# A change to a kernel

A Trainium2 kernel in Tile for eight cores. Each change is traced through the code before it is run; then its result is given, and at the end why.

## The inputs

From the reference program:

~~~python
kernel_name = 'mk_hybrid_d1_jaxref_r8_dc054c'
~~~

The reference program's inputs, by name, type and shape, before any split over the cores:

~~~text
L0_attn_a_x: bfloat16 [1, 2048, 128]
L0_attn_a_Wq: bfloat16 [128, 128]
L0_attn_a_Wk: bfloat16 [128, 128]
L0_attn_a_Wv: bfloat16 [128, 128]
L0_attn_a_Wo: bfloat16 [128, 128]
L0_attn_b_qkv_w: bfloat16 [128, 384]
L0_attn_b_qkv_b: bfloat16 [384]
L0_attn_b_out_w: bfloat16 [128, 128]
L0_attn_b_out_b: bfloat16 [128]
L0_ffn_ln1_g: bfloat16 [128]
L0_ffn_ln1_b: bfloat16 [128]
L0_ffn_Wqkv: bfloat16 [128, 384]
L0_ffn_bqkv: bfloat16 [384]
L0_ffn_Wo: bfloat16 [128, 128]
L0_ffn_bo: bfloat16 [128]
L0_ffn_ln2_g: bfloat16 [128]
L0_ffn_ln2_b: bfloat16 [128]
L0_ffn_gate_w: bfloat16 [128, 8]
L0_ffn_W1: bfloat16 [8, 128, 512]
L0_ffn_b1: bfloat16 [8, 512]
L0_ffn_W2: bfloat16 [8, 512, 128]
L0_ffn_b2: bfloat16 [8, 128]
L0_ffn_rW1: bfloat16 [128, 512]
L0_ffn_rb1: bfloat16 [512]
L0_ffn_rW2: bfloat16 [512, 128]
L0_ffn_rb2: bfloat16 [128]
L0_ffn_coef_w: bfloat16 [128, 2]
L0_ffn_coef_b: bfloat16 [2]
~~~

## The kernel

This version passes the check below. Parts that the changes do not touch are left out, as marked.

~~~python
import numpy as np
import concourse.bass as bass
import concourse.tile as tile
from concourse import mybir
from concourse.kernels.custom_comms.mesh import tile_mesh_allgather_device, tile_mesh_alltoall_device
F32 = mybir.dt.float32
F32R = mybir.dt.float32r
BF = mybir.dt.bfloat16
F16 = mybir.dt.float16
AF = mybir.ActivationFunctionType
ALU = mybir.AluOpType
AX = mybir.AxisListType
G8 = [list(range(8))]
SHIFT = 40.0
SCALE = float(1.0 / np.sqrt(8.0))
BIG = 3.0e38
VOFF = (0, 17, 51, 102)
def input_shard_spec():
    return {}
def _const_table():
    c = np.zeros((128, 512), np.float32)
    p = np.arange(128)
    c[:, 0:128] = np.eye(128)
    c[:, 128] = np.where(p // 32 == 2, -1.0, 0.0)
    c[:, 129] = np.where(p // 32 == 1, -1.0, 0.0)
    c[:, 224:228] = (p[:, None] < 96) & (p[:, None] % 32 // 8 == np.arange(4)[None, :])
    c[:, 130:146] = p[:, None] - 8.0 * np.arange(16)[None, :]
    c[:, 146:162] = (p[:, None] // 8 == np.arange(16)[None, :]).astype(np.float32)
    c[:, 162:178] = -0.5
# ... lines 30 to 39 left out
def _rank_table():
    t = np.zeros((8, 128, 16), np.float32)
    for r in range(8):
        t[r, :, 0] = r
        t[r, :, 1:9] = (np.arange(8) < r).astype(np.float32)[None, :]
    return t
def kernel(tc, ins, outs):
    nc = tc.nc
    I = {k.replace("L0_", ""): v for k, v in ins.items()}
# ... lines 49 to 52 left out
    V = nc.vector
    P = nc.gpsimd
    A = nc.scalar
    T = nc.tensor
    import contextlib
    es = contextlib.ExitStack()
    with es:
        cst = es.enter_context(tc.tile_pool(name="cst", bufs=1))
        wk = es.enter_context(tc.tile_pool(name="wk", bufs=2))
        pp = es.enter_context(tc.tile_pool(name="pp", bufs=3))
        psS = es.enter_context(tc.tile_pool(name="psS", bufs=2, space=bass.MemoryType.PSUM))
        psT = es.enter_context(tc.tile_pool(name="psT", bufs=2, space=bass.MemoryType.PSUM))
        psO = es.enter_context(tc.tile_pool(name="psO", bufs=2, space=bass.MemoryType.PSUM))
        def S():
            return psS.tile([128, 1024], F32, name="S", tag="S")
        def S5():
            return psT.tile([128, 512], F32, name="T", tag="T")
        xx = cst.tile([128, 4, 128], BF, name="xx")
# ... lines 71 to 75 left out
        ct = cst.tile([128, 512], F32, name="ct")
        nc.scalar.dma_start(out=ct[:], in_=ctab[:, :])
        rt = cst.tile([128, 16], F32, name="rt")
        nc.sync.dma_start(out=rt[:], in_=rtab[bass.ds(pid, 1), :, :].rearrange("e p f -> (e p) f"))
        wla = cst.tile([128, 4, 128], BF, name="wla")
        for n, k in enumerate(("Wq", "Wk", "Wv", "Wo")):
            nc.scalar.dma_start(out=wla[:, n, :], in_=I["attn_a_" + k][:, :])
        wqkv = cst.tile([128, 384], BF, name="wqkv")
        nc.sync.dma_start(out=wqkv[:], in_=I["ffn_Wqkv"][:, :])
        wof = cst.tile([128, 128], BF, name="wof")
        nc.sync.dma_start(out=wof[:], in_=I["ffn_Wo"][:, :])
        qkvw = cst.tile([128, 384], BF, name="qkvw")
        nc.sync.dma_start(out=qkvw[:], in_=I["attn_b_qkv_w"][:, :])
        outw = cst.tile([128, 128], BF, name="outw")
        nc.sync.dma_start(out=outw[:], in_=I["attn_b_out_w"][:, :])
        gw = cst.tile([128, 10], BF, name="gw")
        nc.sync.dma_start(out=gw[:, 0:8], in_=I["ffn_gate_w"][:, :])
        nc.sync.dma_start(out=gw[:, 8:10], in_=I["ffn_coef_w"][:, :])
        colb = cst.tile([128, 8], BF, name="colb")
# ... lines 95 to 97 left out
        brow = cst.tile([128, 1424], BF, name="brow")
# ... lines 99 to 110 left out
        w1 = cst.tile([128, 9, 512], BF, name="w1")
        w2 = cst.tile([128, 9, 4, 128], BF, name="w2")
        def load_experts(after):
            ld = []
            for e in range(0, 8, 2):
                ld.append(nc.sync.dma_start(out=w1[:, e : e + 2, :], in_=I["ffn_W1"][e : e + 2].rearrange("e d f -> d e f")))
                ld.append(nc.sync.dma_start(
                    out=w2[:, e : e + 2], in_=I["ffn_W2"][e : e + 2].rearrange("e (c p) d -> p e c d", p=128)))
            ld.append(nc.sync.dma_start(out=w1[:, 8, :], in_=I["ffn_rW1"][:, :]))
            ld.append(nc.sync.dma_start(out=w2[:, 8], in_=I["ffn_rW2"].rearrange("(c p) d -> p c d", p=128)))
            for d in ld:
                tc.add_manual_dep(d.ins, after.ins.name,
                                  mybir.DependencyInfo(mybir.DependencyClass.Sync, mybir.DependencyReason.DATA),
                                  reason="expert weights behind the first exchange")
        ident = ct[:, 0:128]
        sq, sk = ct[:, 128:129], ct[:, 129:130]
# ... lines 127 to 130 left out
        identb = cst.tile([128, 128], BF, name="identb")
        V.tensor_copy(identb[:], ident)
        zeros = cst.tile([128, 512], F16, name="zeros")
        V.memset(zeros[:], 0.0)
        ones = cst.tile([128, 128], F16, name="ones")
        V.memset(ones[:], 1.0)
        negc = cst.tile([128, 1], F32, name="negc")
        V.memset(negc[:], -SHIFT)
        cmask = cst.tile([128, 16], F32, name="cmask")
        V.tensor_scalar(cmask[:], ct[:, 130:146], rt[:, 0:1], BIG, op0=ALU.is_le, op1=ALU.mult)
        lmask = ct[:, 256:384]
        ohe = cst.tile([128, 9, 128], F16, name="ohe")
        colf = cst.tile([128, 8], F32, name="colf")
        g1c, b1c, g2c, b2c = (colf[:, n : n + 1] for n in range(4))
        bvx = cst.tile([128, 128], BF, name="bvx")
        hmb = cst.tile([128, 16], BF, name="hmb")
        pmb = cst.tile([128, 8], BF, name="pmb")
        wpad = {}
        for nm in ("ka", "qa", "kf", "qf", "bq"):
            t = cst.tile([128, 4, 128], BF, name="wp_" + nm)
            if nm in ("ka", "qa"):
                P.memset(t[:], 0.0)
            wpad[nm] = t
        def dup(dst, src, parts=128):
            V.tensor_copy(
                dst[:parts, :, 0:96].rearrange("p g (t x) -> p g t x", t=3),
                src.rearrange("p (g x) -> p g x", x=32).unsqueeze(2).to_broadcast([parts, 4, 3, 32]),
            )
# ... lines 159 to 163 left out
        wvo = cst.tile([128, 256], BF, name="wvo")
        V.tensor_copy(wvo[:], sw[:, 256:512])
        wva, woa = wvo[:, 0:128], wvo[:, 128:256]
        wvf = wqkv[:, 256:384]
        def late_consts():
            for nm in ("kf", "qf", "bq"):
                P.memset(wpad[nm][:], 0.0)
            dup(wpad["kf"], wqkv[:, 128:256])
            dup(wpad["qf"], wqkv[:, 0:128])
            dup(wpad["bq"], brow[0:1, BQ : BQ + 128], 1)
            V.tensor_copy(colf[:, 0:5], colb[:, 0:5])
            V.tensor_copy(bvx[:], colb[:, 4:5].to_broadcast([128, 128]))
            V.tensor_copy(ohe[:], ident[:, 0:9].unsqueeze(2).to_broadcast([128, 9, 128]))
            V.tensor_copy(hmb[:], hmask)
            V.tensor_copy(pmb[:], rt[:, 1:9])
        sets = []
        for n in range(3):
            k = cst.tile([128, 8, 4, 128], F16, name=f"K{n}")
            t = cst.tile([128, 8, 4, 170], F32R, name=f"V{n}")
            sets.append((k, t))
        def clear(n):
            t = sets[n][1][:].rearrange("p r g x -> p (r g) x")
            last = 0
            for i in range(4):
                f = VOFF[i] + 17 * i
                if f > last:
                    A.copy(t[:, :, last:f], zeros[:, 0:1].unsqueeze(2).to_broadcast([128, 32, f - last]))
                A.copy(t[:, :, f + 16 : f + 17], ones[:, 0:32].unsqueeze(2))
                last = f + 17
        def stats(x, n=1):
            mv = wk.tile([128, n, 2], F32, name="mv", tag=f"mv{n}")
            st = wk.tile([128, n, 6], F32, name="st", tag=f"st{n}")
            for k in range(n):
                V.bn_stats(st[:, k, :], x[:, k, :])
                V.bn_aggr(mv[:, k, :], st[:, k, :])
            return mv
        def rpow(mv, n, mul, add):
            v = wk.tile([128, n], F32, name="ve", tag=f"ve{n}")
            r = wk.tile([128, n], F32, name="rr", tag=f"rr{n}")
            P.tensor_scalar(v[:], mv[:, :, 1], mul, add, op0=ALU.mult, op1=ALU.add)
            P.tensor_tensor(r[:], v[:], nhalf[:, 0:n], op=ALU.pow)
            return r
        def norm(dst, x, mv, r, k=0):
            V.tensor_scalar(dst, x, mv[:, k, 0:1], r[:, k : k + 1], op0=ALU.subtract, op1=ALU.mult)
        def split(src, hi, lo, act=False):
            if act:
                A.copy(hi, src)
            else:
                V.tensor_copy(hi, src)
            V.tensor_tensor(lo, src, hi, op=ALU.subtract)
        def expand(dst, src, s, act=False):
            hi = wk.tile([128, 512], F16, name="hi", tag="exp")
            if act:
                A.copy(hi[:], src)
            else:
                V.tensor_copy(hi[:], src)
            V.scalar_tensor_tensor(dst, hi[:], s, src, op0=ALU.mult, op1=ALU.add)
        Qs = []
        for n in range(2):
            q = cst.tile([128, 4, 4, 128], F16, name=f"Q{n}")
            Qs.append(q)
        def qproj(Q, xh, xl, w, bias):
            s = S5()
            for g in range(4):
                o = s[:, 128 * g : 128 * g + 128]
                lw = w[:, g, :]
                T.matmul(o, lhsT=lw, rhs=xh, start=True, stop=False)
                T.matmul(o, lhsT=lw, rhs=xl, start=False, stop=bias is None)
                if bias is not None:
                    T.matmul(o, lhsT=bias[:, g, :], rhs=ones[:], start=False, stop=True)
            t = wk.tile([128, 4, 128], F16, name="qt", tag="qt", bufs=1)
            expand(t[:].rearrange("p g t -> p (g t)"), s[:], sq)
            for i in range(4):
                V.tensor_scalar(Q[:, :, i, :], t[:], ct[:, 224 + i : 225 + i], None, op0=ALU.mult)
        def kv_share(st, sh, wkp, wv, tag):
            K, Vt = st
            s = S5()
            for g in range(4):
                o = s[:, 128 * g : 128 * g + 128]
                T.matmul(o, lhsT=wkp[:, g, :], rhs=sh[:, 0, :], start=True, stop=False)
                T.matmul(o, lhsT=wkp[:, g, :], rhs=sh[:, 1, :], start=False, stop=True)
            kp = wk.tile([128, 512], F16, name="kp", tag="kp")
            expand(kp[:], s[:], sk)
            tile_mesh_allgather_device(
                tc, K[:].rearrange("p r g t -> p r (g t)"), kp[:], "R p f -> S p R f", replica_groups=G8)
            yield
            s = S5()
            o = s[:, 0:128]
            T.matmul(o, lhsT=sh[:, 0, :], rhs=wv, start=True, stop=False)
            T.matmul(o, lhsT=sh[:, 1, :], rhs=wv, start=False, stop=True)
            vp = wk.tile([128, 16, 2, 8], F16, name="vp", tag="vp")
            split(o.rearrange("p (h d) -> p h d", d=8), vp[:, :, 0, :], vp[:, :, 1, :])
            vg = wk.tile([128, 8, 256], F16, name="vg", tag="vg")
            tile_mesh_allgather_device(
                tc, vg[:], vp[:].rearrange("p h t d -> p (h t d)"), "R p f -> S p R f", replica_groups=G8)
            yield
            return vg
        def v_spread(st, vg):
            ins = None
            for i in range(4):
                f = VOFF[i] + 17 * i
                ins = V.tensor_copy(st[1][:, :, :, f : f + 16].rearrange("p r g x -> p (r g) x"),
                              vg[:].rearrange("p r (g i x) -> p (r g) i x", g=4, i=4)[:, :, i, :])
            yield
            return ins
        def newO():
            o = psO.tile([128, 512], F32, name="O", tag="O")
            T.matmul(o[:68, :], lhsT=zeros[:, 0:68], rhs=zeros[:], start=True, stop=False, skip_group_check=True)
            return o
        def pv(O, Vt, kb, g, i, rhs, c0, c1, last):
            T.matmul(
                O[: 17 * (i + 1), 128 * g + c0 : 128 * g + c1],
                lhsT=Vt[:, kb, g, VOFF[i] : VOFF[i] + 17 * (i + 1)],
                rhs=rhs,
                start=False,
                stop=last,
                skip_group_check=True,
            )
        class Flow:
            def __init__(self):
                self.fg, self.bg, self.prev = [], [], []
            def push(self, steps):
                self.fg.extend(steps)
            def start(self, gen, name="c", hi=False):
                ch = {"name": name, "hi": hi, "n": 0, "gen": gen, "wait": 0, "done": False, "val": None}
                self.bg.append(ch)
                return ch
            def adv(self, ch):
                if ch["wait"] > 0:
                    ch["wait"] -= 1
                    return
                ch["n"] += 1
                with nc.named_scope(f'{ch["name"]}_{ch["n"]}'), tc.high_priority() if ch["hi"] else contextlib.nullcontext():
                    try:
                        r = next(ch["gen"])
                    except StopIteration as e:
                        ch["done"], ch["val"] = True, e.value
                if ch["done"]:
                    self.bg.remove(ch)
                    return
                if isinstance(r, list):
                    self.fg[0:0] = r
                    ch["wait"] = len(r)
            def tick(self):
                if self.fg:
                    qk, rest = self.fg.pop(0)
                    s = qk()
                    self.prev.append(lambda: rest(s))
                    if len(self.prev) > 2:
                        self.prev.pop(0)()
                else:
                    while self.prev:
                        self.prev.pop(0)()
                    for ch in self.bg:
                        ch["wait"] = 0
                for ch in list(self.bg):
                    self.adv(ch)
            def drain(self, ch):
                while not ch["done"]:
                    self.tick()
                return ch["val"]
            def go(self, left=0):
                while len(self.fg) > left:
                    self.tick()
            def flush(self):
                self.go()
                while self.prev:
                    self.prev.pop(0)()
        fl = Flow()
        def seg(Q, st, O, last):
            K, Vt = st
            def mk(g, kp):
                def qk():
                    s = S()
                    for k in range(2):
                        T.matmul(s[:, 512 * k : 512 * k + 512], lhsT=K[:, 2 * kp + k, g, :], rhs=Q[:, g, :, :],
                                 start=True, stop=True)
                    pt = pp.tile([128, 1024], F32R, name="P", tag="P")
                    A.activation(pt[:], s[:], AF.Exp, bias=negc[:], scale=SCALE)
                    return pt
                def rest(pt):
                    for i in range(4):
                        for k in range(2):
                            c = 512 * k + 128 * i
                            pv(O, Vt, 2 * kp + k, g, i, pt[:, c : c + 128],
                               0, 128, last and g == 3 and kp == 3 and i == 3 and k == 1)
                return qk, rest
            return [mk(g, kp) for kp in range(4) for g in range(4)]
        def causal_steps(Q, O, st, kbs, base, fin):
            ws = [min(128, 128 - 16 * (kb - base)) for kb in kbs]
            units = []
            for kb, w in zip(kbs, ws):
                units += [(kb, w, g) for g in range(4)]
            steps, bank, used = [], [], 512
            for u in units:
                if used + 4 * u[1] > 512 or (bank and bank[-1][0] != u[0]):
                    bank, used = [], 0
                    if not steps or len(steps[-1]) == 2:
                        steps.append([])
                    steps[-1].append(bank)
                bank.append(u + (used,))
                used += 4 * u[1]
            def mk(banks, end):
                wide = [b[-1][3] + 4 * b[-1][1] for b in banks]
                def qk():
                    s = S()
                    for n, b in enumerate(banks):
                        for kb, w, g, c in b:
                            T.matmul(s[:, 512 * n + c : 512 * n + c + 4 * w], lhsT=st[0][:, kb % 8, g, :],
                                     rhs=Q[:, g, :, 128 - w : 128], start=True, stop=True)
                    pt = pp.tile([128, 1024], F32R, name="P", tag="P")
                    if len(banks) == 2 and wide[0] == wide[1]:
                        v = lambda t: t[:].rearrange("p (b c) -> p b c", b=2)[:, :, 0 : wide[0]]
                    else:
                        v = lambda t: t[:, 0 : 512 * (len(banks) - 1) + wide[-1]]
                    A.activation(v(pt), v(s), AF.Exp, bias=negc[:], scale=SCALE)
                    for n, b in enumerate(banks):
                        kb, w = b[0][0], b[0][1]
                        if kb >= base:
                            dg = pt[:, 512 * n : 512 * n + wide[n]].rearrange("p (a c) -> p a c", c=w)[:, :, 0:16]
                            V.tensor_tensor(dg, dg.bitcast(F32),
                                            cmask[:].unsqueeze(1).to_broadcast([128, wide[n] // w, 16]), op=ALU.min)
                    return pt
                def rest(pt):
                    for n, b in enumerate(banks):
                        for kb, w, g, c in b:
                            for i in range(4):
                                o = 512 * n + c + i * w
                                pv(O, st[1], kb % 8, g, i, pt[:, o : o + w], 128 - w, 128,
                                   end and n == len(banks) - 1 and g == 3 and i == 3)
                return qk, rest
            return [mk(b, fin and n == len(steps) - 1) for n, b in enumerate(steps)]
        def context(O):
            osb = wk.tile([68, 512], F32, name="osb", tag="osb", bufs=1)
            V.tensor_copy(osb[:], O[:68, :])
            yield 1
            s = S5()
            for g in range(4):
                T.matmul(s[:, 64 * g : 64 * g + 36], lhsT=osb[:, 128 * g : 128 * g + 128], rhs=sel, start=True, stop=True)
            t = s[:, 0:256].rearrange("p (g c) -> p g c", g=4)[:, :, 0:36].rearrange("p g (i c) -> p g i c", c=9)
            rs = wk.tile([128, 4, 4], F32, name="rs", tag="rs")
            V.reciprocal(rs[:], t[:, :, :, 8])
            c = wk.tile([128, 128], F32, name="ctx", tag="ctx")
            V.tensor_tensor(
                c[:].rearrange("p (g i d) -> p g i d", g=4, i=4), t[:, :, :, 0:8],
                rs[:].unsqueeze(3).to_broadcast([128, 4, 4, 8]), op=ALU.mult)
            yield 1
            s2 = S5()
            T.transpose(s2[:, 0:128], c[:], ident)
            ch = wk.tile([128, 2, 128], F16, name="ch", tag="ch")
            split(s2[:, 0:128], ch[:, 0, :], ch[:, 1, :])
            yield 1
            return ch
        def doubly(x, tag):
            mv = stats(x[:].unsqueeze(1))
            r = rpow(mv, 1, 1.0 + 1e-5, 1e-10)
            z = wk.tile([128, 128], F32, name="z", tag="z")
            norm(z[:], x[:], mv, r)
            yield 2
            s = S5()
            T.transpose(s[:, 0:128], z[:], ident)
            xg = wk.tile([128, 128], F32, name="xg", tag="xg")
            V.tensor_scalar(xg[:], s[:, 0:128], g1c, b1c, op0=ALU.mult, op1=ALU.add)
            sh = wk.tile([128, 2, 128], F16, name="sh", tag="sh")
            split(xg[:], sh[:, 0, :], sh[:, 1, :])
            return sh
        def unorm(x):
            mv = stats(x[:].unsqueeze(1))
            r = rpow(mv, 1, 1.0, 1e-5)
            u = wk.tile([128, 128], F32, name="u", tag="u", bufs=4)
            norm(u[:], x[:], mv, r)
            return u
        def ffn_tail(O, xres):
# ... lines 437 to 444 left out
            h = wk.tile([128, 128], F32, name="h", tag="h")
            V.tensor_tensor(h[:], o, u[:], op=ALU.add)
            acc = wk.tile([128, 128], F32, name="acc", tag="acc")
# ... lines 448 to 450 left out
            t = wk.tile([128, 128], F32, name="t", tag="t")
# ... lines 452 to 455 left out
            xt = wk.tile([128, 128], F32, name="xt", tag="xt")
            V.tensor_scalar(xt[:], s[:, 0:128], g2c, b2c, op0=ALU.mult, op1=ALU.add)
            xs = wk.tile([128, 2, 128], F16, name="xs", tag="xs")
# ... lines 459 to 465 left out
            lg = wk.tile([128, 10], F32, name="lg", tag="lg")
            V.tensor_copy(lg[:], o)
            mx = wk.tile([128, 2], F32, name="mx", tag="mx")
            V.tensor_reduce(mx[:, 0:1], lg[:, 0:8], axis=AX.X, op=ALU.max)
            V.tensor_reduce(mx[:, 1:2], lg[:, 8:10], axis=AX.X, op=ALU.max)
            d = wk.tile([128, 10], F32, name="d", tag="d")
            V.tensor_scalar(d[:, 0:8], lg[:, 0:8], mx[:, 0:1], None, op0=ALU.subtract)
            V.tensor_scalar(d[:, 8:10], lg[:, 8:10], mx[:, 1:2], None, op0=ALU.subtract)
            ex = wk.tile([128, 10], F32, name="ex", tag="ex")
            P.tensor_tensor(ex[:], econ, d[:], op=ALU.pow)
            sm = wk.tile([128, 2], F32, name="sm", tag="sm")
            V.tensor_reduce(sm[:, 0:1], ex[:, 0:8], axis=AX.X, op=ALU.add)
            V.tensor_reduce(sm[:, 1:2], ex[:, 8:10], axis=AX.X, op=ALU.add)
            ri = wk.tile([128, 2], F32, name="ri", tag="ri")
            V.reciprocal(ri[:], sm[:])
            gc = wk.tile([128, 2], F32, name="gc", tag="gc")
            V.tensor_scalar(gc[:], ex[:, 8:10], ri[:, 1:2], None, op0=ALU.mult)
            V.tensor_tensor(gc[:, 0:1], gc[:, 0:1], ri[:, 0:1], op=ALU.mult)
            w = wk.tile([128, 8], F32, name="w", tag="w")
            V.tensor_scalar(w[:], lg[:, 0:8], mx[:, 0:1], gc[:, 0:1], op0=ALU.is_equal, op1=ALU.mult)
            he = wk.tile([128, 36, 128], F16, name="he", tag="he", bufs=1)
            hf = he[:].rearrange("p u t -> p (u t)")
            w1f = w1[:].rearrange("p e f -> p (e f)")
            def mk(u0, n):
                def qk():
                    s = S()
                    for j in range(n):
                        k = (u0 + j) * 128
                        o = s[:, 128 * j : 128 * j + 128]
                        T.matmul(o, lhsT=w1f[:, k : k + 128], rhs=xs[:, 0, :], start=True, stop=False)
                        e, f = divmod(k, 512)
                        T.matmul(o, lhsT=brow[:, B1 + f : B1 + f + 128], rhs=ohe[:, e, :], start=False, stop=True)
                    A.activation(hf[:, u0 * 128 : (u0 + n) * 128], s[:, 0 : 128 * n], AF.Gelu)
                def rest(s):
                    pass
                return qk, rest
            yield [mk(u0, min(8, 36 - u0)) for u0 in range(0, 36, 8)]
            yield 1
            for e0, n in ((0, 4), (4, 4), (8, 1)):
                s = S5()
# ... lines 506 to 517 left out
        def first_parts(n):
            z = wk.tile([128, 128], F32, name="z", tag="z")
            mv, r = mvr[n // 2]
            norm(z[:], xx[:, n, :], mv, r, n % 2)
            s = S5()
            T.transpose(s[:, 0:128], z[:], ident)
            qs = wk.tile([128, 2, 128], F16, name="qs", tag="qs")
            split(s[:, 0:128], qs[:, 0, :], qs[:, 1, :])
            return qs
        def attn1_tail(O, h, st):
# ... lines 528 to 532 left out
            x1 = wk.tile([128, 128], F32, name="x1", tag="x1")
            V.tensor_tensor(x1[:], o, xo[:, h, :], op=ALU.add)
            sh = yield from doubly(x1, f"f1{h}")
            sx = cst.tile([128, 8, 32], F32, name=f"sx{h}")
# ... lines 537 to 542 left out
            rx = cst.tile([128, 8, 32], F32, name=f"rx{h}")
# ... lines 544 to 547 left out
        def own_x1(rx, h):
            rx2 = wk.tile([128, 16, 8], F32, name="rx2", tag="rx2")
            V.tensor_copy(rx2[:], rx[:, :, 0:16].rearrange("p r j -> p j r"))
            yield 1
            s = S5()
            T.transpose(s[:, 0:128], rx2[:].rearrange("p j r -> p (j r)"), ident)
            x1o = cst.tile([128, 128], F32, name=f"x1o{h}")
            V.tensor_copy(x1o[:], s[:, 0:128])
            yield
            return x1o
        def own_q(rx, h):
            qs = wk.tile([128, 2, 128], F16, name="qs", tag="qs")
            for t in range(2):
                V.tensor_copy(
                    qs[:, t, :].rearrange("p (j r) -> p j r", r=8),
                    rx[:, :, 16 + 8 * t : 24 + 8 * t].bitcast(F16).rearrange("p r j -> p j r"))
            yield 1
            q = Qs[h]
            qproj(q, qs[:, 0, :], qs[:, 1, :], wpad["qf"], wpad["bq"])
            yield
            return q
        def linear_local(x, h):
            mv = stats(x[:].unsqueeze(1))
            r = rpow(mv, 1, 1.0, 1e-5)
            z = wk.tile([128, 128], F32, name="z", tag="z")
            norm(z[:], x[:], mv, r)
            yield 2
            s = S5()
            T.transpose(s[:, 0:128], z[:], ident)
            xh = wk.tile([128, 128], F16, name="xlh", tag="xlh")
            V.tensor_copy(xh[:], s[:, 0:128])
            yield 1
            s = S5()
            for n in range(2):
                o = s[:, 128 * n : 128 * n + 128]
                T.matmul(o, lhsT=qkvw[:, 128 * n : 128 * n + 128], rhs=xh[:], start=True, stop=False)
                T.matmul(o, lhsT=brow[:, BLIN + 128 * n : BLIN + 128 * n + 128], rhs=ones[:], start=False, stop=True)
            t = S5()
            o = t[:, 0:256]
            T.matmul(o, lhsT=xh[:], rhs=qkvw[:, 128:384], start=True, stop=False)
            T.matmul(o, lhsT=ones[:], rhs=brow[:, BLIN + 128 : BLIN + 384], start=False, stop=True)
            mn = wk.tile([128, 384], F32, name="mn", tag="mn", bufs=1)
            V.tensor_scalar(mn[:, 0:256], s[:, 0:256], 0.0, None, op0=ALU.min)
            V.tensor_scalar(mn[:, 256:384], t[:, 0:128], 0.0, None, op0=ALU.min)
            em = wk.tile([128, 384], F32, name="em", tag="em", bufs=1)
            A.activation(em[:], mn[:], AF.Exp)
            qk = wk.tile([128, 384], BF, name="qkl", tag="qkl")
            V.scalar_tensor_tensor(qk[:, 256:384], t[:, 0:128], 0.0, em[:, 256:384], op0=ALU.max, op1=ALU.add)
            va = wk.tile([128, 16, 9], BF, name="va", tag="va")
            V.memset(va[:, :, 8:9], 1.0)
            V.tensor_copy(va[:, :, 0:8], t[:, 128:256].rearrange("p (h d) -> p h d", d=8))
            V.scalar_tensor_tensor(qk[:, 0:256], s[:, 0:256], 0.0, em[:, 0:256], op0=ALU.max, op1=ALU.add)
            yield 2
            s2 = S5()
            T.matmul(s2[:, 0:144], lhsT=qk[:, 256:384], rhs=va[:].rearrange("p h d -> p (h d)"), start=True, stop=True)
            cb = cst.tile([128, 16, 9], BF, name=f"cb{h}")
            V.tensor_tensor(cb[:], s2[:, 0:144].rearrange("p (h d) -> p h d", d=9),
                            hmask.unsqueeze(2).to_broadcast([128, 16, 9]), op=ALU.mult)
            gc = cst.tile([128, 8, 144], BF, name=f"gC{h}")
            tile_mesh_allgather_device(tc, gc[:], cb[:].rearrange("p h d -> p (h d)"), "R p f -> S p R f", replica_groups=G8)
            qxat = wk.tile([128, 2, 16, 128], BF, name="qxat", tag="he", bufs=1)
            qx, at = qxat[:, 0], qxat[:, 1]
            V.tensor_tensor(qx, qk[:, 0:128].unsqueeze(1).to_broadcast([128, 16, 128]),
                            hmb[:].unsqueeze(2).to_broadcast([128, 16, 128]), op=ALU.mult)
            yield 1
            for b in range(4):
                s = S5()
                T.matmul(s[:], lhsT=qk[:, 128:256], rhs=qx[:, 4 * b : 4 * b + 4, :], start=True, stop=True)
                V.tensor_tensor(at[:, 4 * b : 4 * b + 4, :], s[:].rearrange("p (h t) -> p h t", h=4),
                                lmask.unsqueeze(1).to_broadcast([128, 4, 128]), op=ALU.mult)
                yield
            return qk, va, at, gc
        def linear_tail(x, loc, prior, h):
            qk, va, at, gc = loc
            gm = wk.tile([128, 8, 144], BF, name="gm", tag="gm", bufs=1)
# ... lines 623 to 631 left out
            dn = wk.tile([128, 16], F32, name="dn", tag="dn")
            V.tensor_scalar(dn[:], sv[:, :, 8], 1e-6, None, op0=ALU.add)
            V.reciprocal(dn[:], dn[:])
            c = wk.tile([128, 128], F32, name="ctx", tag="ctx")
# ... lines 636 to 640 left out
            ch = wk.tile([128, 2, 128], F16, name="ch", tag="ch")
# ... lines 642 to 648 left out
            x3 = cst.tile([128, 128], F32, name=f"x3{h}")
# ... lines 650 to 653 left out
            qproj(q, sh[:, 0, :], sh[:, 1, :], wpad["qf"], wpad["bq"])
# ... lines 655 to 657 left out
        KV1, KV2 = (2, 0), (1, 2)
        ov = out.rearrange("o (h r p) d -> h p (o r) d", h=2, p=128)
        def f1_in(O, h):
            rx = yield from attn1_tail(O, h, sets[KV1[h]])
            q = yield from own_q(rx, h)
            x1o = yield from own_x1(rx, h)
            return q, x1o
        def mid(O, x1o, h, box):
            x2 = yield from ffn_tail(O, x1o)
            loc = yield from linear_local(x2, h)
            box[h] = loc[3]
            x3, q = yield from linear_tail(x2, loc, box[0] if h else None, h)
            return q, x3
        def last(O, x3, h):
            y = yield from ffn_tail(O, x3)
            yb = cst.tile([128, 128], BF, name=f"yb{h}")
            V.tensor_copy(yb[:], y[:])
            yg = wk.tile([128, 8, 128], BF, name="yg", tag="vg")
            tile_mesh_allgather_device(tc, yg[:], yb[:], "R p f -> S p R f", replica_groups=G8)
            nc.sync.dma_start(out=ov[h], in_=yg[:])
# ... lines 678 to 682 left out
        vga = []
        for h in range(2):
            vga.append(fl.drain(fl.start(kv_share(sets[h], first_parts(h), wpad["ka"], wva, f"a{h}"), f"k{h}")))
            qs = first_parts(2 + h)
            qproj(Qs[h], qs[:, 0, :], qs[:, 1, :], wpad["qa"], None)
        v0 = fl.drain(fl.start(v_spread(sets[0], vga[0]), "v0"))
        load_experts(v0)
        Oa = [newO(), newO()]
        for grp in ([0], [1], [2], [3], [4], [5], [6, 7]):
            fl.push(causal_steps(Qs[0], Oa[0], sets[0], grp, 0, grp == [6, 7]))
        fl.tick()
        clear(1)
        clear(2)
        p = fl.start(v_spread(sets[1], vga[1]), "v1")
        fl.go(4)
        late_consts()
        fl.go()
        for kb in range(8):
            fl.push(causal_steps(Qs[1], Oa[1], sets[0], [kb], 8, False))
        fl.tick()
        fl.tick()
        a = fl.start(f1_in(Oa[0], 0), "f1A")
        for grp in ([8], [9], [10], [11], [12], [13], [14, 15]):
            fl.push(causal_steps(Qs[1], Oa[1], sets[1], grp, 8, grp == [14, 15]))
        fl.go()
        fl.flush()
        b = fl.start(f1_in(Oa[1], 1), "f1B")
        q0, x10 = fl.drain(a)
        O0 = newO()
        fl.push(seg(q0, sets[KV1[0]], O0, False))
        q1, x11 = fl.drain(b)
        fl.push(seg(q0, sets[KV1[1]], O0, True))
        fl.go()
        O1 = newO()
        fl.push(seg(q1, sets[KV1[0]], O1, False) + seg(q1, sets[KV1[1]], O1, True))
        box = {}
        fl.tick()
        fl.tick()
        a = fl.start(mid(O0, x10, 0, box), "mA")
        fl.go()
        fl.flush()
        b = fl.start(mid(O1, x11, 1, box), "mB")
        q0, x30 = fl.drain(a)
        O0 = newO()
        fl.push(seg(q0, sets[KV2[0]], O0, False))
        q1, x31 = fl.drain(b)
        fl.push(seg(q0, sets[KV2[1]], O0, True))
        fl.go()
        O1 = newO()
        fl.push(seg(q1, sets[KV2[0]], O1, False) + seg(q1, sets[KV2[1]], O1, True))
        fl.tick()
        fl.tick()
        a = fl.start(last(O0, x30, 0), "lA")
        fl.go()
        fl.flush()
        b = fl.start(last(O1, x31, 1), "lB")
# ... lines 739 to 741 left out
~~~

## The check

Each version is built for the chip and then run in the instruction-level simulator with its race detector on. The run must end, and the outputs must be finite and agree with the reference within bounds. A version can fail by a data race, a semaphore race, a deadlock, NaN or inf, wrong values, a read of memory that it has not written, or a refusal by the build. The simulator fills memory that was never written with NaN and refuses most reads of bytes that still belong to an earlier tile. Tile gives a tile its slot at its first write; tiles of one tag take their slots in the order in which the code first writes them, while other ready work may be reordered; a deadlock over slots is found when the kernel is built.

## Change 1, to the kernel above

~~~diff
--- before.py
+++ after.py
@@ -11,7 +11,7 @@
 ALU = mybir.AluOpType
 AX = mybir.AxisListType
 G8 = [list(range(8))]
-SHIFT = 40.0
+SHIFT = 113.0
 SCALE = float(1.0 / np.sqrt(8.0))
 BIG = 3.0e38
 VOFF = (0, 17, 51, 102)
@@ -21,9 +21,9 @@
     c = np.zeros((128, 512), np.float32)
     p = np.arange(128)
     c[:, 0:128] = np.eye(128)
-    c[:, 128] = np.where(p // 32 == 2, -1.0, 0.0)
-    c[:, 129] = np.where(p // 32 == 1, -1.0, 0.0)
-    c[:, 224:228] = (p[:, None] < 96) & (p[:, None] % 32 // 8 == np.arange(4)[None, :])
+    m = p % 32
+    c[:, 128] = np.where((m >= 16) & (m < 24), -1.0, 0.0)
+    c[:, 129] = np.where((m >= 8) & (m < 16), -1.0, 0.0)
     c[:, 130:146] = p[:, None] - 8.0 * np.arange(16)[None, :]
     c[:, 146:162] = (p[:, None] // 8 == np.arange(16)[None, :]).astype(np.float32)
     c[:, 162:178] = -0.5
@@ -59,10 +59,10 @@
     with es:
         cst = es.enter_context(tc.tile_pool(name="cst", bufs=1))
         wk = es.enter_context(tc.tile_pool(name="wk", bufs=2))
-        pp = es.enter_context(tc.tile_pool(name="pp", bufs=3))
-        psS = es.enter_context(tc.tile_pool(name="psS", bufs=2, space=bass.MemoryType.PSUM))
-        psT = es.enter_context(tc.tile_pool(name="psT", bufs=2, space=bass.MemoryType.PSUM))
-        psO = es.enter_context(tc.tile_pool(name="psO", bufs=2, space=bass.MemoryType.PSUM))
+        pp = es.enter_context(tc.tile_pool(name="pp", bufs=4))
+        psS = es.enter_context(tc.tile_pool(name="psS", bufs=3, space=bass.MemoryType.PSUM))
+        psT = es.enter_context(tc.tile_pool(name="psT", bufs=1, space=bass.MemoryType.PSUM))
+        psO = es.enter_context(tc.tile_pool(name="psO", bufs=1, space=bass.MemoryType.PSUM))
         def S():
             return psS.tile([128, 1024], F32, name="S", tag="S")
         def S5():
@@ -134,8 +134,6 @@
         V.memset(zeros[:], 0.0)
         ones = cst.tile([128, 128], F16, name="ones")
         V.memset(ones[:], 1.0)
-        negc = cst.tile([128, 1], F32, name="negc")
-        V.memset(negc[:], -SHIFT)
         cmask = cst.tile([128, 16], F32, name="cmask")
         V.tensor_scalar(cmask[:], ct[:, 130:146], rt[:, 0:1], BIG, op0=ALU.is_le, op1=ALU.mult)
         lmask = ct[:, 256:384]
@@ -146,15 +144,17 @@
         hmb = cst.tile([128, 16], BF, name="hmb")
         pmb = cst.tile([128, 8], BF, name="pmb")
         wpad = {}
-        for nm in ("ka", "qa", "kf", "qf", "bq"):
-            t = cst.tile([128, 4, 128], BF, name="wp_" + nm)
-            if nm in ("ka", "qa"):
+        for nm in ("ka", "qa", "kf", "qf", "bq", "bqa", "bk"):
+            t = cst.tile([128, 16, 32], BF, name="wp_" + nm)
+            if nm in ("ka", "qa", "bqa", "bk"):
                 P.memset(t[:], 0.0)
             wpad[nm] = t
+        V.memset(wpad["bk"][0:1, :, 24:25], 1.0)
+        V.memset(wpad["bqa"][0:1, :, 24:25], -SHIFT)
         def dup(dst, src, parts=128):
             V.tensor_copy(
-                dst[:parts, :, 0:96].rearrange("p g (t x) -> p g t x", t=3),
-                src.rearrange("p (g x) -> p g x", x=32).unsqueeze(2).to_broadcast([parts, 4, 3, 32]),
+                dst[:parts, :, 0:24].rearrange("p h (t d) -> p h t d", t=3),
+                src.rearrange("p (h d) -> p h d", d=8).unsqueeze(2).to_broadcast([parts, 16, 3, 8]),
             )
         sw = S5()
         for n in range(4):
@@ -171,6 +171,7 @@
             dup(wpad["kf"], wqkv[:, 128:256])
             dup(wpad["qf"], wqkv[:, 0:128])
             dup(wpad["bq"], brow[0:1, BQ : BQ + 128], 1)
+            V.memset(wpad["bq"][0:1, :, 24:25], -SHIFT)
             V.tensor_copy(colf[:, 0:5], colb[:, 0:5])
             V.tensor_copy(bvx[:], colb[:, 4:5].to_broadcast([128, 128]))
             V.tensor_copy(ohe[:], ident[:, 0:9].unsqueeze(2).to_broadcast([128, 9, 128]))
@@ -218,30 +219,21 @@
             else:
                 V.tensor_copy(hi[:], src)
             V.scalar_tensor_tensor(dst, hi[:], s, src, op0=ALU.mult, op1=ALU.add)
-        Qs = []
-        for n in range(2):
-            q = cst.tile([128, 4, 4, 128], F16, name=f"Q{n}")
-            Qs.append(q)
-        def qproj(Q, xh, xl, w, bias):
+        Qs = [cst.tile([128, 4, 128], F16, name=f"Q{n}") for n in range(2)]
+        def padded(sh, w, bias):
             s = S5()
             for g in range(4):
                 o = s[:, 128 * g : 128 * g + 128]
-                lw = w[:, g, :]
-                T.matmul(o, lhsT=lw, rhs=xh, start=True, stop=False)
-                T.matmul(o, lhsT=lw, rhs=xl, start=False, stop=bias is None)
-                if bias is not None:
-                    T.matmul(o, lhsT=bias[:, g, :], rhs=ones[:], start=False, stop=True)
-            t = wk.tile([128, 4, 128], F16, name="qt", tag="qt", bufs=1)
-            expand(t[:].rearrange("p g t -> p (g t)"), s[:], sq)
-            for i in range(4):
-                V.tensor_scalar(Q[:, :, i, :], t[:], ct[:, 224 + i : 225 + i], None, op0=ALU.mult)
+                T.matmul(o, lhsT=w[:, 4 * g : 4 * g + 4, :], rhs=sh[:, 0, :], start=True, stop=False)
+                T.matmul(o, lhsT=w[:, 4 * g : 4 * g + 4, :], rhs=sh[:, 1, :], start=False, stop=False)
+                T.matmul(o, lhsT=bias[:, 4 * g : 4 * g + 4, :], rhs=ones[:], start=False, stop=True)
+            return s
+        def qproj(Q, sh, w, bias):
+            s = padded(sh, w, bias)
+            expand(Q[:].rearrange("p g t -> p (g t)"), s[:], sq)
         def kv_share(st, sh, wkp, wv, tag):
             K, Vt = st
-            s = S5()
-            for g in range(4):
-                o = s[:, 128 * g : 128 * g + 128]
-                T.matmul(o, lhsT=wkp[:, g, :], rhs=sh[:, 0, :], start=True, stop=False)
-                T.matmul(o, lhsT=wkp[:, g, :], rhs=sh[:, 1, :], start=False, stop=True)
+            s = padded(sh, wkp, wpad["bk"])
             kp = wk.tile([128, 512], F16, name="kp", tag="kp")
             expand(kp[:], s[:], sk)
             tile_mesh_allgather_device(
@@ -266,19 +258,25 @@
                               vg[:].rearrange("p r (g i x) -> p (r g) i x", g=4, i=4)[:, :, i, :])
             yield
             return ins
-        def newO():
-            o = psO.tile([128, 512], F32, name="O", tag="O")
-            T.matmul(o[:68, :], lhsT=zeros[:, 0:68], rhs=zeros[:], start=True, stop=False, skip_group_check=True)
-            return o
-        def pv(O, Vt, kb, g, i, rhs, c0, c1, last):
-            T.matmul(
-                O[: 17 * (i + 1), 128 * g + c0 : 128 * g + c1],
-                lhsT=Vt[:, kb, g, VOFF[i] : VOFF[i] + 17 * (i + 1)],
-                rhs=rhs,
-                start=False,
-                stop=last,
-                skip_group_check=True,
-            )
+        class Out:
+            def __init__(self):
+                self.t = None
+            def pv(self, Vt, kb, g, i, rhs, c0, c1):
+                if self.t is None:
+                    self.t = psO.tile([128, 512], F32, name="O", tag="O")
+                    T.matmul(self.t[:68, :], lhsT=zeros[:, 0:68], rhs=zeros[:], start=True, stop=False, skip_group_check=True)
+                T.matmul(
+                    self.t[: 17 * (i + 1), 128 * g + c0 : 128 * g + c1],
+                    lhsT=Vt[:, kb, g, VOFF[i] : VOFF[i] + 17 * (i + 1)],
+                    rhs=rhs,
+                    start=False,
+                    stop=False,
+                    skip_group_check=True,
+                )
+            def end(self):
+                T.matmul(self.t[:68, :], lhsT=zeros[:, 0:68], rhs=zeros[:], start=False, stop=True, skip_group_check=True)
+                self.sb = wk.tile([68, 512], F32, name="osb", tag="osb")
+                V.tensor_copy(self.sb[:], self.t[:68, :])
         class Flow:
             def __init__(self):
                 self.fg, self.bg, self.prev = [], [], []
@@ -303,21 +301,22 @@
                     return
                 if isinstance(r, list):
                     self.fg[0:0] = r
-                    ch["wait"] = len(r)
+                    ch["wait"] = 2 * len(r)
             def tick(self):
                 if self.fg:
                     qk, rest = self.fg.pop(0)
                     s = qk()
                     self.prev.append(lambda: rest(s))
-                    if len(self.prev) > 2:
+                    if len(self.prev) > 1:
                         self.prev.pop(0)()
                 else:
                     while self.prev:
                         self.prev.pop(0)()
                     for ch in self.bg:
                         ch["wait"] = 0
-                for ch in list(self.bg):
-                    self.adv(ch)
+                for n in range(2):
+                    for ch in list(self.bg):
+                        self.adv(ch)
             def drain(self, ch):
                 while not ch["done"]:
                     self.tick()
@@ -330,73 +329,52 @@
                 while self.prev:
                     self.prev.pop(0)()
         fl = Flow()
+        def step(Q, st, O, units, last, masked=()):
+            K, Vt = st
+            wide = [128 - c for _, c in units]
+            wt = 4 * sum(wide)
+            def qk():
+                ss = [S(), S()]
+                o = 0
+                for (kb, c), w in zip(units, wide):
+                    for g in range(4):
+                        for i in range(4):
+                            T.matmul(ss[i // 2][:, 512 * (i % 2) + o : 512 * (i % 2) + o + w],
+                                     lhsT=K[32 * i : 32 * i + 32, kb, g, :], rhs=Q[32 * i : 32 * i + 32, g, c:],
+                                     start=True, stop=True, skip_group_check=True)
+                        o += w
+                pts = []
+                for s in ss:
+                    pt = pp.tile([128, 1024], F32R, name="P", tag="P")
+                    v = lambda t: t[:].rearrange("p (b c) -> p b c", b=2)[:, :, 0:wt]
+                    A.activation(v(pt), v(s), AF.Exp, scale=SCALE)
+                    o = 0
+                    for (kb, c), w in zip(units, wide):
+                        if kb in masked:
+                            dg = v(pt)[:, :, o : o + 4 * w].rearrange("p b (g c) -> p b g c", c=w)[:, :, :, 0:16]
+                            V.tensor_tensor(dg, dg.bitcast(F32),
+                                            cmask[:].unsqueeze(1).unsqueeze(1).to_broadcast([128, 2, 4, 16]), op=ALU.min)
+                        o += 4 * w
+                    pts.append(pt)
+                return pts
+            def rest(pts):
+                for n, pt in enumerate(pts):
+                    for b in range(2):
+                        o = 512 * b
+                        for (kb, c), w in zip(units, wide):
+                            for g in range(4):
+                                O.pv(Vt, kb, g, 2 * n + b, pt[:, o : o + w], c, 128)
+                                o += w
+                if last:
+                    O.end()
+            return qk, rest
         def seg(Q, st, O, last):
-            K, Vt = st
-            def mk(g, kp):
-                def qk():
-                    s = S()
-                    for k in range(2):
-                        T.matmul(s[:, 512 * k : 512 * k + 512], lhsT=K[:, 2 * kp + k, g, :], rhs=Q[:, g, :, :],
-                                 start=True, stop=True)
-                    pt = pp.tile([128, 1024], F32R, name="P", tag="P")
-                    A.activation(pt[:], s[:], AF.Exp, bias=negc[:], scale=SCALE)
-                    return pt
-                def rest(pt):
-                    for i in range(4):
-                        for k in range(2):
-                            c = 512 * k + 128 * i
-                            pv(O, Vt, 2 * kp + k, g, i, pt[:, c : c + 128],
-                               0, 128, last and g == 3 and kp == 3 and i == 3 and k == 1)
-                return qk, rest
-            return [mk(g, kp) for kp in range(4) for g in range(4)]
-        def causal_steps(Q, O, st, kbs, base, fin):
-            ws = [min(128, 128 - 16 * (kb - base)) for kb in kbs]
-            units = []
-            for kb, w in zip(kbs, ws):
-                units += [(kb, w, g) for g in range(4)]
-            steps, bank, used = [], [], 512
-            for u in units:
-                if used + 4 * u[1] > 512 or (bank and bank[-1][0] != u[0]):
-                    bank, used = [], 0
-                    if not steps or len(steps[-1]) == 2:
-                        steps.append([])
-                    steps[-1].append(bank)
-                bank.append(u + (used,))
-                used += 4 * u[1]
-            def mk(banks, end):
-                wide = [b[-1][3] + 4 * b[-1][1] for b in banks]
-                def qk():
-                    s = S()
-                    for n, b in enumerate(banks):
-                        for kb, w, g, c in b:
-                            T.matmul(s[:, 512 * n + c : 512 * n + c + 4 * w], lhsT=st[0][:, kb % 8, g, :],
-                                     rhs=Q[:, g, :, 128 - w : 128], start=True, stop=True)
-                    pt = pp.tile([128, 1024], F32R, name="P", tag="P")
-                    if len(banks) == 2 and wide[0] == wide[1]:
-                        v = lambda t: t[:].rearrange("p (b c) -> p b c", b=2)[:, :, 0 : wide[0]]
-                    else:
-                        v = lambda t: t[:, 0 : 512 * (len(banks) - 1) + wide[-1]]
-                    A.activation(v(pt), v(s), AF.Exp, bias=negc[:], scale=SCALE)
-                    for n, b in enumerate(banks):
-                        kb, w = b[0][0], b[0][1]
-                        if kb >= base:
-                            dg = pt[:, 512 * n : 512 * n + wide[n]].rearrange("p (a c) -> p a c", c=w)[:, :, 0:16]
-                            V.tensor_tensor(dg, dg.bitcast(F32),
-                                            cmask[:].unsqueeze(1).to_broadcast([128, wide[n] // w, 16]), op=ALU.min)
-                    return pt
-                def rest(pt):
-                    for n, b in enumerate(banks):
-                        for kb, w, g, c in b:
-                            for i in range(4):
-                                o = 512 * n + c + i * w
-                                pv(O, st[1], kb % 8, g, i, pt[:, o : o + w], 128 - w, 128,
-                                   end and n == len(banks) - 1 and g == 3 and i == 3)
-                return qk, rest
-            return [mk(b, fin and n == len(steps) - 1) for n, b in enumerate(steps)]
+            return [step(Q, st, O, [(kb, 0)], last and kb == 7) for kb in range(8)]
+        def causal(Q, st, O):
+            return [step(Q, st, O, [(kb, 16 * kb) for kb in kbs], kbs[-1] == 7, kbs)
+                    for kbs in ((0,), (1,), (2,), (3,), (4, 5), (6, 7))]
         def context(O):
-            osb = wk.tile([68, 512], F32, name="osb", tag="osb", bufs=1)
-            V.tensor_copy(osb[:], O[:68, :])
-            yield 1
+            osb = O.sb
             s = S5()
             for g in range(4):
                 T.matmul(s[:, 64 * g : 64 * g + 36], lhsT=osb[:, 128 * g : 128 * g + 128], rhs=sel, start=True, stop=True)
@@ -501,8 +479,8 @@
                 return qk, rest
             yield [mk(u0, min(8, 36 - u0)) for u0 in range(0, 36, 8)]
             yield 1
-            for e0, n in ((0, 4), (4, 4), (8, 1)):
-                s = S5()
+            for e0, n in ((0, 8), (8, 1)):
+                s = S() if n > 1 else S5()
                 for j in range(n):
                     e = e0 + j
                     o = s[:, 128 * j : 128 * j + 128]
@@ -563,7 +541,7 @@
                     rx[:, :, 16 + 8 * t : 24 + 8 * t].bitcast(F16).rearrange("p r j -> p j r"))
             yield 1
             q = Qs[h]
-            qproj(q, qs[:, 0, :], qs[:, 1, :], wpad["qf"], wpad["bq"])
+            qproj(q, qs, wpad["qf"], wpad["bq"])
             yield
             return q
         def linear_local(x, h):
@@ -577,13 +555,13 @@
             xh = wk.tile([128, 128], F16, name="xlh", tag="xlh")
             V.tensor_copy(xh[:], s[:, 0:128])
             yield 1
-            s = S5()
+            s = S()
             for n in range(2):
                 o = s[:, 128 * n : 128 * n + 128]
                 T.matmul(o, lhsT=qkvw[:, 128 * n : 128 * n + 128], rhs=xh[:], start=True, stop=False)
                 T.matmul(o, lhsT=brow[:, BLIN + 128 * n : BLIN + 128 * n + 128], rhs=ones[:], start=False, stop=True)
-            t = S5()
-            o = t[:, 0:256]
+            t = s[:, 512:768]
+            o = t
             T.matmul(o, lhsT=xh[:], rhs=qkvw[:, 128:384], start=True, stop=False)
             T.matmul(o, lhsT=ones[:], rhs=brow[:, BLIN + 128 : BLIN + 384], start=False, stop=True)
             mn = wk.tile([128, 384], F32, name="mn", tag="mn", bufs=1)
@@ -651,7 +629,7 @@
             sh = yield from doubly(x3, f"f2{h}")
             vg = yield from kv_share(sets[KV2[h]], sh, wpad["kf"], wvf, f"f2{h}")
             q = Qs[h]
-            qproj(q, sh[:, 0, :], sh[:, 1, :], wpad["qf"], wpad["bq"])
+            qproj(q, sh, wpad["qf"], wpad["bq"])
             yield
             yield from v_spread(sets[KV2[h]], vg)
             return x3, q
@@ -680,61 +658,55 @@
             mv = stats(xx[:, 2 * h : 2 * h + 2], 2)
             mvr.append((mv, rpow(mv, 2, 1.0, 1e-5)))
         clear(0)
-        vga = []
-        for h in range(2):
-            vga.append(fl.drain(fl.start(kv_share(sets[h], first_parts(h), wpad["ka"], wva, f"a{h}"), f"k{h}")))
+        def piece_in(h):
+            vg = yield from kv_share(sets[h], first_parts(h), wpad["ka"], wva, f"a{h}")
             qs = first_parts(2 + h)
-            qproj(Qs[h], qs[:, 0, :], qs[:, 1, :], wpad["qa"], None)
-        v0 = fl.drain(fl.start(v_spread(sets[0], vga[0]), "v0"))
+            yield
+            qproj(Qs[h], qs, wpad["qa"], wpad["bqa"])
+            yield
+            return (yield from v_spread(sets[h], vg))
+        v0 = fl.drain(fl.start(piece_in(0), "k0"))
+        p = fl.start(piece_in(1), "k1")
+        with tc.issue_after(v0.ins):
+            late_consts()
         load_experts(v0)
-        Oa = [newO(), newO()]
-        for grp in ([0], [1], [2], [3], [4], [5], [6, 7]):
-            fl.push(causal_steps(Qs[0], Oa[0], sets[0], grp, 0, grp == [6, 7]))
-        fl.tick()
+        OA, OB = Out(), Out()
+        fl.push(causal(Qs[0], sets[0], OA))
+        fl.drain(p)
         clear(1)
         clear(2)
-        p = fl.start(v_spread(sets[1], vga[1]), "v1")
-        fl.go(4)
-        late_consts()
         fl.go()
-        for kb in range(8):
-            fl.push(causal_steps(Qs[1], Oa[1], sets[0], [kb], 8, False))
+        fl.push(seg(Qs[1], sets[0], OB, False))
         fl.tick()
-        fl.tick()
-        a = fl.start(f1_in(Oa[0], 0), "f1A")
-        for grp in ([8], [9], [10], [11], [12], [13], [14, 15]):
-            fl.push(causal_steps(Qs[1], Oa[1], sets[1], grp, 8, grp == [14, 15]))
+        a = fl.start(f1_in(OA, 0), "f1A")
+        fl.push(causal(Qs[1], sets[1], OB))
         fl.go()
         fl.flush()
-        b = fl.start(f1_in(Oa[1], 1), "f1B")
+        b = fl.start(f1_in(OB, 1), "f1B")
         q0, x10 = fl.drain(a)
-        O0 = newO()
-        fl.push(seg(q0, sets[KV1[0]], O0, False))
+        OA, OB = Out(), Out()
+        fl.push(seg(q0, sets[KV1[0]], OA, False))
         q1, x11 = fl.drain(b)
-        fl.push(seg(q0, sets[KV1[1]], O0, True))
+        fl.push(seg(q0, sets[KV1[1]], OA, True))
         fl.go()
-        O1 = newO()
-        fl.push(seg(q1, sets[KV1[0]], O1, False) + seg(q1, sets[KV1[1]], O1, True))
+        fl.push(seg(q1, sets[KV1[0]], OB, False) + seg(q1, sets[KV1[1]], OB, True))
         box = {}
         fl.tick()
-        fl.tick()
-        a = fl.start(mid(O0, x10, 0, box), "mA")
+        a = fl.start(mid(OA, x10, 0, box), "mA")
         fl.go()
         fl.flush()
-        b = fl.start(mid(O1, x11, 1, box), "mB")
+        b = fl.start(mid(OB, x11, 1, box), "mB")
         q0, x30 = fl.drain(a)
-        O0 = newO()
-        fl.push(seg(q0, sets[KV2[0]], O0, False))
+        OA, OB = Out(), Out()
+        fl.push(seg(q0, sets[KV2[0]], OA, False))
         q1, x31 = fl.drain(b)
-        fl.push(seg(q0, sets[KV2[1]], O0, True))
+        fl.push(seg(q0, sets[KV2[1]], OA, True))
         fl.go()
-        O1 = newO()
-        fl.push(seg(q1, sets[KV2[0]], O1, False) + seg(q1, sets[KV2[1]], O1, True))
+        fl.push(seg(q1, sets[KV2[0]], OB, False) + seg(q1, sets[KV2[1]], OB, True))
         fl.tick()
-        fl.tick()
-        a = fl.start(last(O0, x30, 0), "lA")
+        a = fl.start(last(OA, x30, 0), "lA")
         fl.go()
         fl.flush()
-        b = fl.start(last(O1, x31, 1), "lB")
+        b = fl.start(last(OB, x31, 1), "lB")
         fl.drain(a)
         fl.drain(b)
~~~

### Trace

1. The diff in order.
 - `SHIFT` goes 40 to 113. Columns 128/129 of `ct` get new masks; 224:228 go.
 - Pools: `pp` 3 to 4, `psS` 2 to 3, `psT` and `psO` 2 to 1.
 - `negc` goes. `wpad` tiles become [128,16,32], with `bqa` and `bk` added and column 24 filled; `dup` writes 0:24.
 - `Qs` become [128,4,128]. `padded` and a new `qproj` appear, and `kv_share` uses `padded`.
 - `Out` replaces `newO`/`pv`; `osb` goes to two slots.
 - `Flow` runs two advances per tick, `prev` depth 1, wait `2 * len(r)`.
 - `step`, `seg`, `causal` are new, with 32-row matmuls.
 - FFN output takes one `S` tile; `linear_local` puts `s` and `t` in one `S` tile.
 - The driver gets `piece_in`, `issue_after`, late `clear(1)`/`clear(2)`, and lazy outputs.

2. PSUM space. An `S` tile is 4096 bytes, two banks: 3 × 2 + 1 + 1 = 8 banks. That is exactly the eight there are.

3. Arithmetic of the new head layout. Head h = 4g + i lands on output rows 32i..32i+31 of group g. `dup` places three copies of eight dims in 0:24. `expand` computes `hi*s + src`. With `sq` at -1 on rows 16..23, Q holds (hi, hi, lo); with `sk` at -1 on rows 8..15, K holds (hi, lo, hi). The sum is hi·hi + hi·lo + lo·hi, as needed.
 Row 24 gives 1 × -113; 113 is exact in bf16 and fp16. Scaled by 0.35355 this is -39.95, close to the old -40, and a common factor cancels in `reciprocal`. Rows 25..31 are zero by the memset.

4. Are all bytes of the bias operands written? `padded` reads all 128 partitions of `bias`. `bk` and `bqa` are zeroed in the loop, `bq` in `late_consts`, and then partition 0 is filled. `kf`, `qf`, `bq` are traced before `f1A` starts. The dup calls for `ka`/`qa` are left out, but their shapes follow from `dup`: 128 columns into 16 × 8. Each operand has its writer.

5. Do different row tiles meet in one PSUM bank? The Trainium skill's PSUM page says matmuls from different row tiles must not write one bank × quadrant together. The output is `ss[i // 2][:, 512 * (i % 2) + o : ...]`. Row tile 0 goes to ss[0] bank 0, 1 to ss[0] bank 1, 2 to ss[1] bank 0, 3 to ss[1] bank 1. Four tiles, four banks. A slot reused later by another row tile has an `A.activation` read in between, which the new tile must wait for. `O` is written only by 128-row matmuls.
 Is start partition 96 legal? The TensorE page lists starts 0/32/64/96 and tile (96,0), and both operands start at 32i. Legal in hardware terms; a stricter test in the builder is not visible.

6. Loop of `step`. For kb 0: w = 128, o runs 0,128,256,384, wt = 512. For (4,5): w = 64 and 48, wt = 448; kb 5 starts at o = 256. For (6,7): 32 and 16, wt = 192. The Exp reads [128,2,wt] from each tile, precisely the columns written. `start=True` on later columns clears bits only, and nothing accumulates there.
 `rest` restarts o at 512b and walks the same (kb, g) order with i = 2n + b, matching `ss[i // 2]`. The mask takes the first 16 columns of each w-wide piece, where c = 16kb; the old code did this with w = 128 - 16(kb - base). Indices agree.

7. Slots of `P` and `S`. A tick runs `qk` (two new `P`) with one entry in `prev` (two older ones), then pops the older. At most four live, and there are four slots. Two `S` tiles per step are first written in order and freed by their Exp; three slots suffice.

8. One `psO` slot: can OB begin before OA ends? `prev` is first-in first-out. The last OA `rest` calls `O.end()`, whose copy frees the bank, before the first OB `rest` traces its `psO.tile`. Is `O.sb` set before `context` reads it? After `fl.go()` the last OA step remains in `prev`; `fl.tick()` makes the length 2, pops it, and only then does `fl.start(f1_in(OA, 0), ...)` come. The same holds for mA and lA; the B chains follow `flush`. `osb` has two slots, and a third one waits only for a `context` traced earlier.
 The start matmul covers `[:68, :]`, so later `start=False` writes find bits set in three quadrants, and `end` adds zeros.

9. One `psT` slot. One way to a deadlock is a chain that writes a second `S5` tile before the last read of its first. `context`, `doubly`, `own_x1`, `own_q`, `kv_share`, `first_parts` all finish with one before the next. `linear_local` held two, and the diff moves them to one `S` tile: 0:256 in bank 0, 512:768 in bank 1. Parts of attn1_tail, ffn_tail and linear_tail are left out; no overlap there is printed.

10. The FFN list wait. Five steps give wait 10. If yielded on the first advance of a tick, the second takes it to 9; after four ticks it is 1; in the fifth tick the fifth `qk` runs first, then the chain reaches zero and proceeds. So `he` is traced written before its reads. Could B's `he` (shared tag with A's `qxat`, one slot) come before A's reads of `at`? Between mA's start and mB's, 15 remaining plus 5 list ticks give 40 advances less 10 waits, 30. The old code gave 35 ticks less 5, also 30. A is as far along as before.

11. FFN output: j up to 7 ends at column 1024, inside `S`; no 128-wide piece crosses a bank. The lines consuming it are partly left out.

12. `clear(1)` now follows `v_spread` into V1. With f = 0, 34, 85, 153 the data take f..f+15, while `clear` writes 17:34, 51:85, 102:153 and f+16. Disjoint, and V1 is first read in the later `causal(Qs[1], sets[1], OB)`. `sets[0]` is rewritten only by f1B, after `flush`.

13. `issue_after(v0.ins)`: `piece_in` returns the `v_spread` instruction. The Vector part of `late_consts` queues behind it, and `v0` needs nothing from `late_consts`. No cycle.

14. SBUF growth per partition: `Qs` -6144, `qt` -1024, `negc` -32, `wpad` +2048, `pp` +4096, `osb` +2048: net +992. Visible tiles add up to roughly 144,200 (`cst`) + 50,700 (`wk`) + 16,384 (`pp`) = about 211,300 bytes, against about 212,992 usable. Lines are left out, so this stays a real doubt without a printed overrun.

15. Weighing. No printed line yields a race, a wrong index or an unwritten read. The remaining risks are the tight SBUF total and an overlap of `S5` tiles in left-out lines. The riskiest new access is the four row tiles writing scores side by side; `ss[i // 2][:, 512 * (i % 2) + o` closes it by giving each its own bank. The forecast is a pass.

Verdict before the run: it passes the check (chance of passing: 71 in 100).

### Result

The version passed the check.

## Why change 1 passed

A near version read memory that it had not written, or went out of bounds:

~~~text
concourse.bass_interp.WorkerFailure: Worker process crashed during simulation: 1 (exit code 1), 2 (exit code 1), 3 (exit code 1), 4 (exit code 1), 5 (exit code 1), 6 (exit code 1), 7 (exit code 1), 8 (exit code 1)
Worker 1 raised RuntimeError: Attempt to read data for sbuf tensor he_2430 (id: 220) accessed memory that's uninitialized
(The other workers' errors are in this exception's `raised`, and on stderr.)
~~~

From that version to this one:

~~~diff
--- before.py
+++ after.py
@@ -302,5 +302,5 @@
                 if isinstance(r, list):
                     self.fg[0:0] = r
-                    ch["wait"] = len(r)
+                    ch["wait"] = 2 * len(r)
             def tick(self):
                 if self.fg:
~~~

The near version is broken in `Flow`. `tick` now calls `adv` on each chain twice, so a wait counted in advances runs down twice as fast. The FFN chain yields five steps (8, 8, 8, 8 and 4 of the 36 units of `he`) and must not resume until every `qk` has written its share. `ch["wait"] = 2 * len(r)` gives 10.

If the list is yielded on the first advance of a tick, the wait is 9 after that tick and 1 after four more. The fifth step is then traced before the wait reaches zero, and the next advance only reaches `yield 1`. If it is yielded on the second advance, five ticks bring 10 to 0 and the chain resumes in the sixth.

The near version differs only in `ch["wait"] = len(r)`. Its 5 is spent after two or three list ticks. The expert matmuls, whose lines are partly left out, would then be traced after three or four steps, ahead of the last writes of `he`. The message names `he_2430` as uninitialized. Tile orders conflicting accesses as traced and cannot supply a write that comes later. The message names the tile but not the reading instruction. The old kernel was safe with `len(r)` because it advanced once per tick.

On a chip. No chip run of this version is shown, and a pass in the simulator leaves that open.

The trace in hindsight. The forecast was right. Step 10 decided it: wait 10 and the fifth `qk` before the chain proceeds recount correctly, as do its 30 advances between the starts of `mA` and `mB` under both schemes. The last step gave the row tiles as the riskiest access, while the near run failed at the wait that step 10 had closed.

Step 14 is off: "roughly 144,200 (`cst`)". The printed `cst` tiles come to about 143,200 bytes, so the total is near 210,300. Its net +992 is right.

The pass settles, for the build and simulator, the SBUF fit, the builder's acceptance of 32-row operands at partition 96, and the `psT` overlaps that step 9 left open. Steps 4, 9, 10, 11 and 14 rested partly on left-out lines.

To carry over. When a scheduler begins to advance its chains more than once per tick, recount every wait held in advances against the steps it must outlast, for a yield on either advance of a tick. The writer of each buffer must be traced before its reader.
